# A change to a kernel

A Trainium2 kernel in raw Bass. Each change is traced through the code before it is run; then its result is given, and at the end why.

## The inputs

The reference program's inputs, by name, type and shape:

~~~text
x: float32 [16, 256, 256]
ctx_1024: float32 [16, 77, 256]
L0_attn_w_qkv: float32 [768, 256]
L0_attn_w_out: float32 [256, 256]
L0_attn_b_out: float32 [256]
L0_xattn_Wq: float32 [256, 256]
L0_xattn_bq: float32 [256]
L0_xattn_Wk: float32 [256, 256]
L0_xattn_bk: float32 [256]
L0_xattn_Wv: float32 [256, 256]
L0_xattn_bv: float32 [256]
L0_ffn_ln1_weight: float32 [256]
L0_ffn_ln1_bias: float32 [256]
L0_ffn_ln2_weight: float32 [256]
L0_ffn_ln2_bias: float32 [256]
L0_ffn_qkv_weight: float32 [384, 256]
L0_ffn_proj_weight: float32 [256, 256]
L0_ffn_router_weight: float32 [8, 256]
L0_ffn_moe_w1: float32 [8, 256, 512]
L0_ffn_moe_w2: float32 [8, 512, 256]
~~~

## The kernel

This version passes the check below. Parts that the changes do not touch are left out, as marked.

~~~python
from contextlib import ExitStack
import numpy as np
import concourse.bass as bass
from concourse import mybir
F32 = mybir.dt.float32
F32R = mybir.dt.float32r
BF16 = mybir.dt.bfloat16
I32 = mybir.dt.int32
U32 = mybir.dt.uint32
ALU = mybir.AluOpType
ACT = mybir.ActivationFunctionType
AX = mybir.AxisListType.X
P = 128
B, N, D = 16, 256, 256
TOKENS = B * N
C = D // P
T = N // P
HD = 16
CTX = 77
H, KV = 16, 4
REP = H // KV
NI = 4
SENDS = 3
GROUPS = TOKENS // P // NI
TILES = TOKENS // P
E, F = 8, 512
# ... lines 27 to 29 left out
MOE_TILES = 2 * TOKENS // P + E - 1
EPS = 1e-5
LOW = -1e38
BIG = 3.4028234663852886e38
class Steps:
    def __init__(self, eng, sem):
        self.eng, self.sem, self.base, self.n = eng, sem, 0, 0
    def mark(self, ins):
        ins.then_inc(self.sem, 1)
        self.n += 1
        return self.base + self.n
    def need(self, value):
        self.eng.wait_ge(self.sem, value)
    def need_apart(self, value):
        wait_apart(self.eng, self.sem, value)
    def chain(self, ins):
        self.need(self.mark(ins))
# ... lines 47 to 53 left out
def wait(eng, sem, value):
    if not isinstance(value, int) or value > 0:
        eng.wait_ge(sem, value)
def wait_apart(eng, sem, value):
    eng.wait_ge(sem, value)
    eng.nop(nofuse=True)
def bcast(ap, shape):
    return ap.to_broadcast(shape)
class Batch:
    def __init__(self, turn, par):
        self.turn, self.par, self.n = turn, par, turn * 2 + par
    def off(self, d):
        return Batch(self.turn + (self.par + d) // 2, (self.par + d) % 2)
    @property
    def there(self):
        return not isinstance(self.n, int) or 0 <= self.n < B
def upto(n):
    return min(n, B) if isinstance(n, int) else n
class Memory:
    def __init__(self, nc, stack, prefix):
        self.nc, self.stack, self.prefix = nc, stack, prefix
    def sb(self, name, shape, dt=F32):
        return self.stack.enter_context(self.nc.sbuf_tensor(f"{self.prefix}_{name}", shape, dt))
    def ps(self, name, shape):
        return self.stack.enter_context(self.nc.psum_tensor(f"{self.prefix}_{name}", shape, F32))
    def sem(self, name):
        return self.stack.enter_context(self.nc.semaphore(f"{self.prefix}_{name}"))
# ... lines 81 to 84 left out
        ins = nc.tensor.matmul(out, a_lo, b_hi, start=False, stop=(stop and i == len(pairs) - 1))
    return ins
def layer_norm_stats(steps, nc, rows, stats, mv, to_pool):
    k = rows.shape[1]
    for t in range(k):
        last = steps.mark(nc.vector.bn_stats(stats[:, t, :], rows[:, t, :]))
    steps.need_apart(last)
    for t in range(k):
        ins = nc.vector.bn_aggr(mv[:, t, :], stats[:, t, :])
        if t < k - 1:
            steps.mark(ins)
    ins.then_inc(to_pool, 1)
# ... lines 97 to 202 left out
def two_attentions(nc, mem_all, dram, const, kept, keep):
    with ExitStack() as stack:
# ... lines 205 to 208 left out
        resid, x2_out = keep["resid"], keep["x2_out"]
# ... lines 210 to 227 left out
        xv = m.sb("xv", [CTX, D])
        sc = m.sb("sc", [P, T, CTX])
        top = m.sb("top", [P, T])
        prob = m.sb("prob", [P, T, CTX])
# ... lines 232 to 243 stand in the diff
        p_kv = [m.ps(f"p_kv{t}", [P, 2 * D]) for t in range(T)]
        p_num = [m.ps("p_num_v", [P, 2 * D]), m.ps("p_num_p", [P, 2 * D])]
        p_v, p_p = p_num
        p_out = p_att = m.ps("p_out_att", [P, 2, D])
        p_o = m.ps("p_o", [P, T, D])
        x_t_in = kept["x_t_in"]
        x_tok_in, ctx_in = ([m.sem(f"{n}{i}") for i in range(2)] for n in ("x_tok_in", "ctx_in"))
        s_ready, var_ready, var_done, rstd_ready = (
            [m.sem(f"{n}{i}") for i in range(2)] for n in ("s_ready", "var_ready", "var_done", "rstd_ready"))
# ... lines 253 to 262 stand in the diff
            for j in repeat(B // 2 - 3):
                step(Batch(j + 2, 0))
                step(Batch(j + 2, 1))
            for b in range(B - 2, B + 3):
                step(Batch(b // 2, b % 2))
# ... lines 268 to 272 left out
        with nc.Block() as block:
            @block.sync
            def _(sp):
                def load_x_t(k):
                    wait(sp, x_split, k.n - 1)
                    sp.dma_start(x_t[k.par][:, :, :], dram["x_t"][:, :, bass.ds(k.n * N, N)]).then_inc(x_t_in[k.par], 16)
                def load_later_weights():
                    for name in ("ln1_w", "ln1_b", "ln2_w", "ln2_b"):
                        sp.dma_start(keep[name][:, :], dram[name]).then_inc(keep["weights_in"], 16)
                    for name in ("w_qkv2", "w_router"):
                        sp.dma_start(keep[name][:, :, :], dram[name]).then_inc(keep["weights_in"], 16)
                    for half in range(2):
                        sp.dma_start(keep["w_proj"][half * P // 2:(half + 1) * P // 2, :, :], dram["w_proj"])\
                          .then_inc(keep["weights_in"], 16)
                def load_experts(k):
                    sp.dma_start(keep["w1"][:, k.n:k.n + 1, :], dram["moe_w1_rows"][:, k.n:k.n + 1, :])\
                      .then_inc(keep["experts_in"], 16)
                    sp.dma_start(keep["w2"][:, 2 * k.n:2 * k.n + 2, :], dram["moe_w2_rows"][:, 2 * k.n:2 * k.n + 2, :])\
                      .then_inc(keep["experts_in"], 16)
                def load(k):
                    if k.off(2).there:
                        load_x_t(k.off(2))
                    wait(sp, s_ready[0], k.n - 1)
                    sp.dma_start(x_tok[k.par][:, :, :], dram["x_rows"][:, bass.ds(k.n * T, T), :])\
                      .then_inc(x_tok_in[k.par], 16)
                    wait(sp, v_mm, k.n - 1)
                    sp.dma_start(ctx_b[k.par][:, :, :], dram["ctx_t"][:, :, bass.ds(k.n * CTX, CTX)])\
                      .then_inc(ctx_in[k.par], 16)
# ... lines 301 to 317 stand in the diff
                    ins = nc.gpsimd.memset(v[i][:, :, :, P:P + 1], 1.0)
                ins.then_inc(ones_set, 1)
                pool.wait_ge(weights_in, 48)
                def root(which, turns):
                    wait_apart(pool, var_ready[which], turns)
                    nc.gpsimd.tensor_scalar(var[which][:, :], mv[which][:, :, 1], EPS, None, ALU.add).then_inc(var_done[which], 1)
                    pool.wait_ge(var_done[which], turns)
                    nc.gpsimd.tensor_tensor(rstd[which][:, :], var[which][:, :], const["minus_half"][:, 0:T], ALU.pow)\
                      .then_inc(rstd_ready[which], 1)
# ... lines 327 to 330 left out
                def step(k):
                    ahead, nxt, pre, old = k.off(2), k.off(1), k.off(-1), k.off(-2)
                    if pre.there:
                        root(0, pre.n + 1)
                        pool.wait_ge(x1_ready, pre.n + 1)
                        wait(pool, s_ready[1], pre.n - 1)
                        nc.gpsimd.tensor_tensor(x1_bv[pre.par][:, :, :], x1[pre.par][:, :, :],
                                                bcast(b_v[:, :].unsqueeze(1), [P, T, D]), ALU.add).then_inc(x1_bv_ready, 1)
                    if nxt.there:
                        pool.wait_ge(x_tok_in[nxt.par], nxt.turn * 16 + 16)
                        nc.gpsimd.tensor_tensor(x_tok[nxt.par][:, :, :], x_tok[nxt.par][:, :, :],
                                                bcast(b_out[:, :].unsqueeze(1), [P, T, D]), ALU.add).then_inc(bias_added, 1)
                    if ahead.there:
                        x_low(ahead)
                    if old.there:
                        root(1, old.n + 1)
                        pool.wait_ge(rstd_ready[1], old.n + 1)
# ... lines 348 to 353 stand in the diff
            def _(act):
                def q_features(k):
                    act.wait_ge(q_mm, k.n + 1)
# ... lines 357 to 359 left out
                def kv_features(k, t):
                    act.wait_ge(kv_mm, k.n * T + t + 1)
                    if t == 0:
                        wait(act, k_ready, k.n)
# ... lines 364 to 376 left out
                def x1_t_copy(k):
                    act.wait_ge(x1_t_mm, k.n + 1)
                    wait(act, s_mm, k.n)
                    nc.scalar.activation(x1_t[:, :, :], p_x1[:, :, :], ACT.Copy).then_inc(x1_t_ready, 1)
                def exponentials(k):
                    act.wait_ge(sc_ready, k.n + 1)
                    wait(act, p_t_mm, k.n)
                    for t in range(T):
                        nc.scalar.activation(prob[:, t, :], sc[:, t, :], ACT.Exp, bias=top[:, t:t + 1],
                                             accum_out=total[k.par][:, t:t + 1]).then_inc(exp_done, 1)
                def prob_t_copy(k):
                    act.wait_ge(p_t_mm, k.n + 1)
                    wait(act, o_mm, k.n)
                    nc.scalar.activation(prob_t[:, :, :], p_p[0:CTX, 0:T * P].rearrange("p (t n) -> p t n", t=T),
                                         ACT.Copy).then_inc(prob_t_ready, 1)
                def xv_copy(k):
                    act.wait_ge(v_mm, k.n + 1)
                    nc.scalar.activation(xv[:, :], p_v[0:CTX, 0:D], ACT.Copy).then_inc(xv_ready, 1)
                def normalise_and_store(k):
# ... lines 396 to 402 stand in the diff
                    ahead, nxt, pre, old, older = k.off(2), k.off(1), k.off(-1), k.off(-2), k.off(-3)
                    if old.there:
                        prob_t_copy(old)
                        xv_copy(old)
# ... lines 407 to 425 left out
            def _(dve):
                steps = Steps(dve, dve_step)
                def q_combine(k):
                    dve.wait_ge(q_exp, k.n + 1)
                    wait(dve, num_mm, k.n - 1)
                    nc.vector.scalar_tensor_tensor(q[k.par][:, :, :].rearrange("p c n -> p (c n)"), e_q[:, :], 1.0, r_q[:, :],
                                                   ALU.min, ALU.add).then_inc(q_ready, 1)
                def k_combine(n):
                    dve.wait_ge(kv_act, n.n * T + T)
                    wait(dve, sum_mm, n.n - 1)
                    nc.vector.scalar_tensor_tensor(k[n.par][:, :, :], e_k[:, :, :], 1.0, r_k[:, :, :],
                                                   ALU.min, ALU.add).then_inc(k_ready, 1)
# ... lines 438 to 449 left out
                def divide(n):
                    dve.wait_ge(num_mm, n.n + 1)
                    products = [p_num[t][:, 0:C * (P + P // HD)].rearrange("p (c e) -> p c e", c=C) for t in range(T)]
                    for t in range(T):
                        last = steps.mark(nc.vector.tensor_scalar(den[:, t, :].rearrange("p (c h) -> p c h", c=C),
# ... lines 455 to 511 left out
                def step(n):
                    nxt, pre, old = n.off(1), n.off(-1), n.off(-2)
# ... lines 514 to 535 left out
            def _(pe):
# ... lines 537 to 546 left out
                def project_kv(n, t):
                    wait(pe, kv_act, (n.n - 1) * T + t + 1)
                    rows = slice(t * P, (t + 1) * P)
# ... lines 550 to 581 left out
                def project_out(n):
                    pe.wait_ge(att_split, n.n + 1)
                    for t in range(T):
                        rows = slice(t * P, (t + 1) * P)
# ... lines 586 to 628 left out
                def step(n):
                    nxt, pre, old = n.off(1), n.off(-1), n.off(-2)
# ... lines 631 to 657 left out
class Banks:
    def __init__(self, m, name, banks, order):
        self.banks = [m.ps(f"{name}{i}", [P, 512]) for i in range(banks)]
        self.full = [m.sem(f"{name}_full{i}") for i in range(banks)]
        self.free = [m.sem(f"{name}_free{i}") for i in range(banks)]
# ... lines 663 to 668 left out
        bank, turn = self.turn(*what)
# ... lines 670 to 672 left out
        bank, turn = self.turn(*what)
# ... lines 674 to 679 left out
        bank, turn = self.turn(*what)
        eng.wait_ge(self.free[bank], turn + 1)
def send_rows(nc, dram, keep, g, tiles):
    for u in tiles:
        for k in range(2):
            nc.gpsimd.indirect_dma_start(
                out=dram["dispatched"], out_offset=bass.IndirectOffsetOnAxis(ap=keep["slot_u"][g % SENDS][:, u, k:k + 1], axis=0),
                in_=keep["xh2"][g % SENDS][:, u, :], in_offset=None).then_inc(keep["scattered"][g % SENDS], 16)
def batch_axis_attention(nc, mem_all, dram, const, keep):
    BLK = P // B
    HALF = P // 2
    with ExitStack() as stack:
        m = Memory(nc, stack, "ba")
# ... lines 693 to 703 stand in the diff
        k_diag = [m.sb(f"k_diag{i}", [P, 2, BLK, KV, B]) for i in range(2)]
        v_turned = m.sb("v_turned", [P, BLK, 2, KV, B])
        v_diag = [m.sb(f"v_diag{i}", [P, BLK, P]) for i in range(2)]
        prob = [m.sb(f"prob{i}", [P, 32, B]) for i in range(2)]
# ... lines 708 to 710 left out
        h_rows = m.sb("h_rows", [P, NI, D])
# ... lines 712 to 720 left out
        masked = m.sb("masked", [P, NI, 2, E])
        hot = m.sb("hot", [P, NI, 2, E])
        slot = m.sb("slot", [P, NI, 2])
        tokens = m.sb("tokens", [P, TILES])
# ... lines 725 to 731 stand in the diff
        for n in range(-2, GROUPS + 1):
            for what, g, parts in (("s", n, 2), ("kv", n + 1, 1), ("q", n + 1, 2), ("p", n, 2), ("x", n + 2, 2), ("o", n, 2),
                                   ("v", n + 1, 2), ("a", n, 2), ("h", n - 1, 2)):
# ... lines 735 to 741 stand in the diff
        with nc.Block() as block:
            @block.gpsimd
            def _(pool):
                done = s["pool_const"]
                nc.gpsimd.iota(experts[:, :], [[1, E]], base=0, channel_multiplier=0,
                               allow_small_or_imprecise_dtypes=True).then_inc(done, 1)
                nc.gpsimd.iota(segments[:, :], [[SEGMENT, E]], base=0, channel_multiplier=0,
                               allow_small_or_imprecise_dtypes=True).then_inc(done, 1)
                nc.gpsimd.memset(picked[:, NI, :], 0.0).then_inc(done, 1)
                nc.gpsimd.memset(count[:, :], 0.0).then_inc(done, 1)
                nc.gpsimd.memset(one_e[:, :], 1.0).then_inc(done, 1)
                nc.gpsimd.memset(tail[:, :, :], 0.0).then_inc(done, 1)
                nc.gpsimd.iota(tail_no[:, :], [[P, 2]], base=2 * TOKENS, channel_multiplier=1,
                               allow_small_or_imprecise_dtypes=True).then_inc(done, 1)
                nc.gpsimd.iota(tile_no[:, :], [[1, MOE_TILES]], base=0, channel_multiplier=0,
                               allow_small_or_imprecise_dtypes=True).then_inc(done, 1)
                nc.gpsimd.iota(tokens[:, :], [[1, TILES]], base=0, channel_multiplier=TILES,
                               allow_small_or_imprecise_dtypes=True).then_inc(done, 1)
                pool.wait_ge(done, 9)
# ... lines 761 to 788 stand in the diff
                pool.wait_ge(s["keep_done"], GROUPS * 2)
# ... lines 790 to 812 stand in the diff
                        nc.scalar.activation(out[:, c], bank[:, :], ACT.Identity, bias=bias[:, c:c + 1], scale=scale[:, c:c + 1])\
                          .then_inc(free, 1)
                def x_turned(g):
# ... lines 816 to 832 left out
                def exponential(g, i):
                    act.wait_ge(s["shift_done"], 2 * g + i + 1)
                    nc.scalar.activation(prob[i][:, :, :], prob[i][:, :, :], ACT.Exp).then_inc(s["exp_done"], 1)
# ... lines 836 to 882 left out
                        gates(n - 2)
                    if there(n - 1):
                        second_rows(n - 1)
# ... lines 886 to 907 stand in the diff
                    if g >= 2:
                        for i in range(2):
                            bank_of.wait_full(dve, "s", g - 2, i)
                    for ip in range(2):
                        src = bank[:, ip * P:(ip + 1) * P].rearrange("p (b t) -> p b t", b=BLK).unsqueeze(2)
                        ins = nc.vector.tensor_tensor(k_diag[g % 2][:, ip, :, :, :], bcast(src, [P, BLK, KV, B]),
                                                      bcast(own_kv[:, :].unsqueeze(1).unsqueeze(3), [P, BLK, KV, B]), ALU.mult)
                        if ip == 0:
                            steps.mark(ins)
                    ins.then_inc(s["k_ready"], 1)
                def values(g):
# ... lines 919 to 930 left out
                    dve.sem_inc(s["v_turned"], 1)
                def score_top(g, i):
# ... lines 933 to 937 left out
                    shifted_scores = steps.mark(nc.vector.tensor_tensor(
                        prob[i][:, :, :], scores, bcast(top[i][:, :].unsqueeze(2), [P, 32, B]), ALU.subtract))
                    steps.need(shifted_scores)
                    dve.sem_inc(free, 1)
                    dve.sem_inc(s["shift_done"], 1)
                def normalise_prob(g, i):
                    dve.wait_ge(s["exp_done"], 2 * g + i + 1)
                    steps.chain(nc.vector.tensor_reduce(total[i][:, :], prob[i][:, :, :], AX, ALU.add))
                    steps.chain(nc.vector.reciprocal(rec[i][:, :], total[i][:, :]))
                    nc.vector.tensor_tensor(prob[i][:, :, :], prob[i][:, :, :],
                                            bcast(rec[i][:, :].unsqueeze(2), [P, 32, B]), ALU.mult).then_inc(s["prob_ready"], 1)
                added = {}
                def add(g, i):
                    bank, free = bank_of.read(dve, "a", g, i)
# ... lines 952 to 958 stand in the diff
                    dve.sem_inc(s["h_ready"], 1)
                def route_pick(g):
                    if g == 0:
                        dve.wait_ge(s["pool_const"], 11)
                    dve.wait_ge(s["logits_mm"], g + 1)
                    steps.need_apart(steps.mark(nc.vector.tensor_copy(logits[:, :, :],
                                                                      p_r[:, 0:NI * E].rearrange("p (u e) -> p u e", e=E))))
                    for u in range(NI):
                        last = steps.mark(nc.vector.max(best[:, u, :], logits[:, u, :]))
                    steps.need_apart(last)
                    leader = best[:, :, 0:1]
                    wait(dve, s["slots_ready"], g)
                    steps.mark(nc.vector.tensor_tensor(shifted[:, :, 0:E], logits[:, :, :], bcast(leader, [P, NI, E]),
# ... lines 972 to 975 left out
                    for u in range(NI):
                        last = steps.mark(nc.vector.max_index(best_at[:, u, :], best[:, u, :], logits[:, u, :]))
                    steps.need(last)
                    rows = xh2[g % SENDS]
# ... lines 980 to 982 left out
                    for k in range(2):
                        last = steps.mark(nc.vector.tensor_tensor(hot[:, :, k, :], bcast(chosen[:, :, k:k + 1], [P, NI, E]),
# ... lines 985 to 988 left out
                def route_slots(g):
                    dve.wait_ge(s["gates_exp"], g + 1)
                    steps.chain(nc.vector.tensor_reduce(gate_sum[:, :], shifted[:, :, 0:E], AX, ALU.add))
                    steps.chain(nc.vector.reciprocal(gate_rec[:, :], gate_sum[:, :]))
                    steps.mark(nc.vector.tensor_tensor(xh2[g % SENDS][:, :, D + 3:D + 5], shifted[:, :, E:E + 2],
                                                       bcast(gate_rec[:, :].unsqueeze(2), [P, NI, 2]), ALU.mult))
                    dve.wait_ge(s["place_mm"], g + 1)
                    places = p_r[:, NI * E:(2 * NI + 1) * E].rearrange("p (u e) -> p u e", e=E)
                    steps.chain(nc.vector.tensor_tensor(place[:, :, :], places[:, 0:NI, :],
                                                        bcast(count[:, :].unsqueeze(1), [P, NI, E]), ALU.add))
                    steps.mark(nc.vector.tensor_tensor(count[:, :], places[:, NI, :], count[:, :], ALU.add))
                    steps.chain(nc.vector.tensor_tensor(place[:, :, :], place[:, :, :],
                                                        bcast(segments[:, :].unsqueeze(1), [P, NI, E]), ALU.add))
                    steps.chain(nc.vector.tensor_tensor(masked[:, :, :, :], bcast(place[:, :, :].unsqueeze(2), [P, NI, 2, E]),
                                                        hot[:, :, :, :], ALU.mult))
# ... lines 1004 to 1011 stand in the diff
                        normalise_prob(n, 0)
                        normalise_prob(n, 1)
                    if there(n + 1):
                        keys(n + 1)
                        values(n + 1)
                    if there(n - 1) and n < GROUPS:
# ... lines 1018 to 1025 stand in the diff
                        if n == GROUPS - 1:
                            second_statistics(n)
                    if there(n - 2):
                        route_slots(n - 2)
                dve.wait_ge(s["keep_done"], GROUPS * 2)
            @block.tensor
            def _(pe):
                ident = const["identity"]
                pe.wait_ge(keep["weights_in"], 128)
                def turn_rows(g, what, ready, rows):
                    pe.wait_ge(ready, g + 1)
# ... lines 1037 to 1058 left out
                def scores(g):
                    pe.wait_ge(s["k_ready"], g + 1)
# ... lines 1061 to 1078 left out
                def turn_prob(g, i):
                    pe.wait_ge(s["prob_ready"], 2 * g + i + 1)
# ... lines 1081 to 1085 left out
                def turn_values(g):
                    pe.wait_ge(s["v_turned"], g + 1)
# ... lines 1088 to 1158 left out
def experts(nc, mem_all, dram, const, keep):
    with ExitStack() as stack:
        m = Memory(nc, stack, "ex")
        count, experts, segments, one_e, tile_no = (keep[n] for n in ("count", "experts", "segments", "one_e", "tile_no"))
        n_tiles, up_to, before = m.sb("n_tiles", [P, E]), m.sb("up_to", [P, E]), m.sb("before", [P, E])
# ... lines 1164 to 1167 left out
        wide, hot_t = m.sb("wide", [P, MOE_TILES, E]), m.sb("hot_t", [P, MOE_TILES, E])
# ... lines 1169 to 1191 left out
        s = {n: m.sem(n) for n in names}
        xm_in = [m.sem(f"xm_in{i}") for i in range(2)]
        ym_out = [m.sem(f"ym_out{i}") for i in range(2)]
# ... lines 1195 to 1199 left out
        TURNS = [(0, 2), (2, 2)] + [(first, WIDEST) for first in range(4, TILES - 4, WIDEST)] + [(TILES - 4, 2), (TILES - 2, 2)]
# ... lines 1201 to 1205 left out
        var_ready, var_done, rstd_ready, shift_ready, out_ready = (
            m.sem(n) for n in ("var_ready", "var_done", "rstd_ready", "shift_ready", "out_ready"))
        y_in = [m.sem(f"y_in{i}") for i in range(DEPTH)]
        out_stored = [m.sem(f"out_stored{i}") for i in range(2)]
        def end_sync(sp):
            for par in range(2):
                sp.wait_ge(ym_out[par], 16 * (LAST // 2 + 1 - par))
            for j, (first, wide) in enumerate(TURNS):
                i = j % DEPTH
                wait(sp, out_ready, j - DEPTH + 1)
# ... lines 1216 to 1218 left out
        def end_pool(pool):
            for j, (first, wide) in enumerate(TURNS):
                par = j % 2
                wait_apart(pool, var_ready, j + 1)
                wait(pool, shift_ready, j - 1)
# ... lines 1224 to 1227 left out
                nc.gpsimd.tensor_tensor(en_rstd[par][:, 0:wide], en_var[par][:, 0:wide], const["minus_half"][:, 0:wide], ALU.pow)\
                  .then_inc(rstd_ready, 1)
        def end_vector(dve, steps):
            V = nc.vector
            def move_mean(j):
                par, wide = j % 2, TURNS[j][1]
                dve.wait_ge(rstd_ready, j + 1)
                wait(dve, out_ready, j - 1)
                V.scalar_tensor_tensor(en_shift[par][:, 0:wide], en_mv[par][:, 0:wide, 0], -1.0, en_rstd[par][:, 0:wide],
                                       ALU.mult, ALU.mult).then_inc(shift_ready, 1)
            for j, (first, wide) in enumerate(TURNS):
                i, par = j % DEPTH, j % 2
# ... lines 1240 to 1246 stand in the diff
                    move_mean(j - 1)
            move_mean(len(TURNS) - 1)
        def end_scalar(act):
            for j, (first, wide) in enumerate(TURNS):
                i, par = j % DEPTH, j % 2
                act.wait_ge(shift_ready, j + 1)
                wait(act, out_stored[par], j // 2 * 16)
                for t in range(wide):
                    ins = nc.scalar.activation(out_rows[:, par, t, :], y_rows[:, i, 0, t, :], ACT.Identity,
                                               bias=en_shift[par][:, t:t + 1], scale=en_rstd[par][:, t:t + 1])
                ins.then_inc(out_ready, 1)
                act.wait_ge(out_ready, j + 1)
                act.dma_start(dram["out_group"][:, :, first:first + wide, :], out_rows[:, par, 0:wide, :])\
# ... lines 1260 to 1276 left out
        with nc.Block() as block:
            @block.sync
            def _(sp):
                sp.wait_ge(s["tails_ready"], 1)
                with sp.Fori(0, E) as e:
                    row = sp.value_load(tail_i[0:1, bass.ds(e, 1)], min_val=0, max_val=E * SEGMENT - 2 * P)
                    sp.dma_start(dram["dispatched"][bass.ds(row, 2 * P), :].rearrange("(t p) d -> p t d", p=P),
                                 keep["tail"][:, :, :]).then_inc(s["tails_out"], 16)
                sp.wait_ge(s["tails_out"], 16 * E)
                for i in range(SENDS):
                    sp.wait_ge(keep["scattered"][i], (GROUPS + SENDS - 1 - i) // SENDS * NI * 2 * 16)
                sp.wait_ge(s["table_ready"], 1)
                def load(t, par):
                    row = sp.value_load(first_i[0:1, bass.ds(t, 1)], min_val=0, max_val=E * SEGMENT - P)
                    wait(sp, s["x_mm"], t - 1)
                    wait(sp, s["token_ready"], t - 1)
                    sp.dma_start(xm[par][:, :], dram["dispatched"][bass.ds(row, P), :]).then_inc(xm_in[par], 16)
# ... lines 1294 to 1317 left out
            def _(act):
# ... lines 1319 to 1325 left out
                def x_copy(t, par):
                    act.wait_ge(s["x_mm"], t + 1)
                    wait(act, s["x_split"], t - 1)
                    for c in range(C):
                        ins = nc.scalar.activation(xm_t[par][:, c, :], p_x[:, c, :], ACT.Identity,
                                                   bias=keep["ln2_b"][:, c:c + 1], scale=keep["ln2_w"][:, c:c + 1])
# ... lines 1332 to 1341 left out
                def first(turn, t, par):
# ... lines 1343 to 1356 left out
            def _(dve):
                V = nc.vector
                steps = Steps(dve, s["dve_step"])
# ... lines 1360 to 1426 left out
                def first(turn, t, par):
# ... lines 1428 to 1451 left out
            def _(pe):
# ... lines 1453 to 1486 left out
                def first(turn, t, par):
# ... lines 1488 to 1510 left out
def constants(nc, m, dram):
    const = {
        "identity": m.sb("identity", [P, P]),
        "head_mask": m.sb("head_mask", [P, 8]),
        "minus_half": m.sb("minus_half", [P, NI]),
# ... lines 1516 to 1523 left out
    step, dve_step = m.sem("const_step"), m.sem("const_dve_step")
    with nc.Block() as block:
        @block.gpsimd
        def _(pool):
            nc.gpsimd.memset(identity[:, :], 0.0).then_inc(step, 1)
            nc.gpsimd.memset(head_mask[:, :], 1.0).then_inc(step, 1)
            nc.gpsimd.memset(const["minus_half"][:, :], -0.5).then_inc(step, 1)
            nc.gpsimd.memset(prefix[:, :], 1.0).then_inc(step, 1)
            nc.gpsimd.memset(const["ones"][:, :], 1.0).then_inc(step, 1)
# ... lines 1533 to 1559 left out
def decoder_kernel(nc, dram):
    with ExitStack() as stack:
# ... lines 1562 to 1564 left out
        rows = "(t p) d -> p t d"
        dram = dict(dram)
        dram["x_rows"] = dram["x"].rearrange(rows, p=P)
        dram["moe_w1_rows"] = dram["moe_w1"].rearrange("p e c f -> p (e c) f")
        dram["moe_w2_rows"] = dram["moe_w2"].rearrange("p e k h -> p (e k) h")
        dram["dispatched"] = scratch("dispatched", [E * SEGMENT, ROW])
        dram["results"] = scratch("results", [2 * TOKENS + 2 * P, D])
        dram["results_of"] = [dram["results"][k * TOKENS:(k + 1) * TOKENS, :].rearrange("(p i) d -> p i d", p=P)
# ... lines 1573 to 1579 stand in the diff
        keep |= {name: m.sb(name, [P, C]) for name in ("ln1_w", "ln1_b", "ln2_w", "ln2_b")}
        with ExitStack() as attention_stack:
            n = Memory(nc, attention_stack, "shared")
            kept = {"w_qkv_hi": n.sb("w_qkv_hi", [P, C, 3 * D], F32R), "w_qkv_lo": n.sb("w_qkv_lo", [P, C, 3 * D], F32R),
                    "w_out_hi": n.sb("w_out_hi", [P, C, D], F32R), "w_out_lo": n.sb("w_out_lo", [P, C, D], F32R),
                    "w_v": n.sb("w_v", [P, C, D]),
                    "x_t": [n.sb(f"x_t{i}", [P, C, N]) for i in range(2)], "x_t_in": [n.sem(f"x_t_in{i}") for i in range(2)],
                    "b_out": n.sb("b_out", [P, D]), "b_v": n.sb("b_v", [P, D]), "qk": n.sb("qk", [P, C, B * CTX]),
                    "k_bias": n.sb("k_bias", [P, B * CTX]), "weights_in": n.sem("weights_in")}
            context_keys(nc, m, dram, const, kept)
            two_attentions(nc, m, dram, const, kept, keep)
        keep |= {
            "xh2": [m.sb(f"xh2{i}", [P, NI, ROW]) for i in range(SENDS)],
# ... lines 1593 to 1599 left out
            "scattered": [m.sem(f"scattered{i}") for i in range(SENDS)],
# ... lines 1601 to 1650 left out
~~~

## The check

Each version is built for the chip and then run in the instruction-level simulator with its race detector on. The run must end, and the outputs must be finite and agree with the reference within bounds. A version can fail by a data race, a semaphore race, a deadlock, NaN or inf, wrong values, a read of memory that it has not written, or a refusal by the build. The simulator fills memory that was never written with NaN and refuses most reads of bytes that still belong to an earlier tile.

## Change 1, to the kernel above

~~~diff
--- before.py
+++ after.py
@@ -232,12 +232,13 @@
         total = [m.sb(f"total{i}", [P, T]) for i in range(2)]
         total_rec = m.sb("total_rec", [P, T])
         prob_t = m.sb("prob_t", [CTX, T, P])
-        x2 = [m.sb(f"x2_{i}", [P, T, D]) for i in range(2)]
+        x2 = [m.sb(f"x2_{i}", [P, T, D + 1]) for i in range(2)]
         s = [m.sb(f"s{i}", [P, T, D]) for i in range(2)]
         stats = [m.sb(f"stats{i}", [P, T, 6]) for i in range(2)]
         mv = [m.sb(f"mv{i}", [P, T, 2]) for i in range(2)]
         var = [m.sb(f"var{i}", [P, T]) for i in range(2)]
         scaled_mean, shift = m.sb("scaled_mean", [P, T]), m.sb("shift", [P, T])
+        own_var = m.sb("own_var", [P, T])
         rstd = [m.sb(f"rstd{i}", [P, T]) for i in range(2)]
         p_sum = p_x1 = m.ps("p_sum_x1", [P, C, N])
         p_q = p_s = m.ps("p_q_s", [P, C, N])
@@ -253,10 +254,10 @@
         (ones_set, q_mm, kv_mm, sum_mm, num_mm, out_mm, q_exp, kv_act, att_mm, q_ready, k_ready, diag_ready, att_ready, att_high, att_split, x_high,
          x_split,
          bias_added, x1_ready, x1_bv_ready, x1_t_mm, s_mm, p_t_mm, v_mm, o_mm, x1_t_ready, sc_ready, exp_done,
-         prob_t_ready, xv_ready, x2_ready, mean_scaled, shift_ready, dve_step) = (m.sem(n) for n in (
+         prob_t_ready, xv_ready, x2_ready, mean_scaled, shift_ready, own_var_step, x2_scale_ready, dve_step) = (m.sem(n) for n in (
              "ones_set", "q_mm", "kv_mm", "sum_mm", "num_mm", "out_mm", "q_exp", "kv_act", "att_mm", "q_ready", "k_ready",
              "diag_ready", "att_ready", "att_high", "att_split", "x_high", "x_split", "bias_added", "x1_ready", "x1_bv_ready", "x1_t_mm", "s_mm", "p_t_mm", "v_mm",
-             "o_mm", "x1_t_ready", "sc_ready", "exp_done", "prob_t_ready", "xv_ready", "x2_ready", "mean_scaled", "shift_ready", "dve_step"))
+             "o_mm", "x1_t_ready", "sc_ready", "exp_done", "prob_t_ready", "xv_ready", "x2_ready", "mean_scaled", "shift_ready", "own_var_step", "x2_scale_ready", "dve_step"))
         def pipeline(step, repeat):
             for b in range(-1, 4):
                 step(Batch(b // 2, b % 2))
@@ -301,17 +302,19 @@
                     load_experts(k)
                 def place_rows(k):
                     sp.wait_ge(x2_ready, k.n + 1)
+                    sp.wait_ge(x2_scale_ready, k.n + 1)
                     for t in range(T):
                         eighths = slice(t * P // T + k.n, (t + 1) * P // T, B)
                         sp.dma_start(resid[eighths, :, :], x2[k.par][:, t, :]).then_inc(x2_out[k.par], 16)
                 load(Batch(0, 0))
                 load(Batch(0, 1))
                 load_later_weights()
-                for n in range(2, B + 3):
+                BEHIND = 5
+                for n in range(2, B + BEHIND):
                     if n < B:
                         load(Batch(n // 2, n % 2))
-                    if n >= 3:
-                        place_rows(Batch((n - 3) // 2, (n - 3) % 2))
+                    if n >= BEHIND:
+                        place_rows(Batch((n - BEHIND) // 2, (n - BEHIND) % 2))
             @block.gpsimd
             def _(pool):
                 for i in range(2):
@@ -348,6 +351,16 @@
                         nc.gpsimd.tensor_tensor(scaled_mean[:, :], mv[1][:, :, 0], rstd[1][:, :], ALU.mult).then_inc(mean_scaled, 1)
                         wait_apart(pool, mean_scaled, old.n + 1)
                         nc.gpsimd.tensor_scalar(shift[:, :], scaled_mean[:, :], -1.0, None, ALU.mult).then_inc(shift_ready, 1)
+                        done = old.n * 3
+                        nc.gpsimd.tensor_tensor(own_var[:, :], mv[1][:, :, 1], rstd[1][:, :], ALU.mult).then_inc(own_var_step, 1)
+                        pool.wait_ge(own_var_step, done + 1)
+                        nc.gpsimd.tensor_tensor(own_var[:, :], own_var[:, :], rstd[1][:, :], ALU.mult).then_inc(own_var_step, 1)
+                        wait_apart(pool, own_var_step, done + 2)
+                        nc.gpsimd.tensor_scalar(own_var[:, :], own_var[:, :], EPS, None, ALU.add).then_inc(own_var_step, 1)
+                        pool.wait_ge(own_var_step, done + 3)
+                        wait(pool, x2_out[old.par], old.turn * T * 16)
+                        nc.gpsimd.tensor_tensor(x2[old.par][:, :, D], own_var[:, :], const["minus_half"][:, 0:T], ALU.pow)\
+                          .then_inc(x2_scale_ready, 1)
                 x_low(Batch(0, 0))
                 pipeline(step, plain_repeat(pool))
             @block.scalar
@@ -396,7 +409,7 @@
                     wait(act, x2_out[k.par], k.turn * T * 16)
                     act.wait_ge(shift_ready, k.n + 1)
                     for t in range(T):
-                        ins = nc.scalar.activation(x2[k.par][:, t, :], s[1][:, t, :], ACT.Identity,
+                        ins = nc.scalar.activation(x2[k.par][:, t, 0:D], s[1][:, t, :], ACT.Identity,
                                                    bias=shift[:, t:t + 1], scale=rstd[1][:, t:t + 1])
                     ins.then_inc(x2_ready, 1)
                 def step(k):
@@ -693,11 +706,9 @@
         w_qkv, w_proj, w_router, ln1_w, ln1_b, ln2_w, ln2_b = (
             keep[n] for n in ("w_qkv2", "w_proj", "w_router", "ln1_w", "ln1_b", "ln2_w", "ln2_b"))
         prefix, ones, ident_b, hidden_keys, own_kv = (const[n] for n in ("prefix", "ones", "ident_b", "hidden_keys", "own_kv"))
-        stats_x, stats_h = m.sb("stats_x", [P, NI, 6]), m.sb("stats_h", [P, NI, 6])
-        mv_x, mv_h = m.sb("mv_x", [P, NI, 2]), m.sb("mv_h", [P, NI, 2])
+        stats_h, mv_h = m.sb("stats_h", [P, NI, 6]), m.sb("mv_h", [P, NI, 2])
         var, mean = m.sb("var", [P, NI]), m.sb("mean", [P, NI])
-        rstd_x, rstd_h = m.sb("rstd_x", [P, NI]), m.sb("rstd_h", [P, NI])
-        shift_x, shift_h = m.sb("shift_x", [P, NI]), m.sb("shift_h", [P, NI])
+        rstd_h, shift_h = m.sb("rstd_h", [P, NI]), m.sb("shift_h", [P, NI])
         xh1 = m.sb("xh1", [P, NI, D])
         xn_t = m.sb("xn_t", [P, C, NI * P])
         q_t = [m.sb(f"q_t{i}", [P, 2, BLK, REP, B]) for i in range(2)]
@@ -725,7 +736,7 @@
         tail_no = m.sb("tail_no", [P, 2])
         xh2, slot_u, count, experts, segments, one_e, tile_no, tail = (
             keep[n] for n in ("xh2", "slot_u", "count", "experts", "segments", "one_e", "tile_no", "tail"))
-        resid = keep["resid"]
+        resid, x2_out = keep["resid"], keep["x2_out"]
         def there(g):
             return 0 <= g < GROUPS
         order = []
@@ -735,7 +746,7 @@
                 order += [(what, g, i) for i in range(parts) if there(g)]
         bank_of = Banks(m, "bank", 7, order)
         p_r = m.ps("p_r", [P, 512])
-        names = ("pool_const x_var h_var x_rstd h_rstd xh1_ready k_ready v_turned shift_done exp_done prob_ready "
+        names = ("pool_const h_var h_rstd xh1_ready k_ready v_turned shift_done exp_done prob_ready "
                  "h_ready keep_done xh2_ready logits_mm shifted_ready gates_exp picked_ready place_mm slots_ready "
                  "pool_step dve_step").split()
         s = {n: m.sem(n) for n in names}
@@ -761,28 +772,26 @@
                 nc.gpsimd.memset(tail[:, :, D + 1:D + 3], -1.0).then_inc(done, 1)
                 nc.gpsimd.tensor_copy(tail[:, :, D:D + 1], tail_no[:, :].unsqueeze(2)).then_inc(done, 1)
                 steps = Steps(pool, s["pool_step"])
-                def root(which, g, mv, rstd, shift):
-                    wait_apart(pool, s[f"{which}_var"], g + 1)
-                    steps.chain(nc.gpsimd.tensor_scalar(var[:, :], mv[:, :, 1], EPS, None, ALU.add))
-                    wait(pool, s["xh1_ready" if which == "x" else "xh2_ready"], g)
-                    steps.chain(nc.gpsimd.tensor_tensor(rstd[:, :], var[:, :], const["minus_half"][:, :], ALU.pow))
-                    steps.chain(nc.gpsimd.tensor_tensor(mean[:, :], mv[:, :, 0], rstd[:, :], ALU.mult))
-                    nc.gpsimd.tensor_scalar(shift[:, :], mean[:, :], -1.0, None, ALU.mult).then_inc(s[f"{which}_rstd"], 1)
+                def root(g):
+                    wait_apart(pool, s["h_var"], g + 1)
+                    steps.chain(nc.gpsimd.tensor_scalar(var[:, :], mv_h[:, :, 1], EPS, None, ALU.add))
+                    wait(pool, s["xh2_ready"], g)
+                    steps.chain(nc.gpsimd.tensor_tensor(rstd_h[:, :], var[:, :], const["minus_half"][:, :], ALU.pow))
+                    steps.chain(nc.gpsimd.tensor_tensor(mean[:, :], mv_h[:, :, 0], rstd_h[:, :], ALU.mult))
+                    nc.gpsimd.tensor_scalar(shift_h[:, :], mean[:, :], -1.0, None, ALU.mult).then_inc(s["h_rstd"], 1)
                 def scatter(g, tiles):
                     wait_apart(pool, s["slots_ready"], g + 1)
                     send_rows(nc, dram, keep, g, tiles)
                 def residual(g):
                     pool.wait_ge(s["h_ready"], 2 * g + 2)
                     for i in range(2):
-                        rows = resid[:, g * NI + 2 * i:g * NI + 2 * i + 2, :]
+                        rows = resid[:, g * NI + 2 * i:g * NI + 2 * i + 2, 0:D]
                         nc.gpsimd.tensor_tensor(rows, rows, h_rows[:, 2 * i:2 * i + 2, :], ALU.add).then_inc(s["keep_done"], 1)
-                for n in range(-2, GROUPS + 2):
-                    if there(n + 2):
-                        root("x", n + 2, mv_x, rstd_x, shift_x)
+                for n in range(1, GROUPS + 2):
                     if there(n - 3) and n < GROUPS:
                         scatter(n - 3, range(0, 3))
                     if there(n - 1):
-                        root("h", n - 1, mv_h, rstd_h, shift_h)
+                        root(n - 1)
                         residual(n - 1)
                     if there(n - 3):
                         scatter(n - 3, range(3 if n < GROUPS else 0, NI))
@@ -790,23 +799,26 @@
             @block.scalar
             def _(act):
                 act.wait_ge(keep["weights_in"], 128)
-                def normalise(g, which, rows, out, rstd, shift, ready):
-                    act.wait_ge(s[f"{which}_rstd"], g + 1)
-                    for u in range(NI):
-                        ins = nc.scalar.activation(out[:, u, 0:D], rows(u), ACT.Identity, bias=shift[:, u:u + 1],
-                                                   scale=rstd[:, u:u + 1])
-                    ins.then_inc(ready, 1)
+                for par in range(2):
+                    act.wait_ge(x2_out[par], B // 2 * T * 16)
                 def first_rows(g):
                     if g >= 1:
                         for c in range(C):
                             bank_of.wait_full(act, "x", g - 1, c)
-                    normalise(g, "x", lambda u: resid[:, g * NI + u, :], xh1, rstd_x, shift_x, s["xh1_ready"])
+                    for u in range(NI):
+                        rows = resid[:, g * NI + u, :]
+                        ins = nc.scalar.activation(xh1[:, u, :], rows[:, 0:D], ACT.Identity, scale=rows[:, D:D + 1])
+                    ins.then_inc(s["xh1_ready"], 1)
                 def second_rows(g):
                     wait(act, keep["scattered"][g % SENDS], g // SENDS * NI * 2 * 16)
                     if g >= SENDS:
                         for c in range(C):
                             bank_of.wait_full(act, "h", g - SENDS, c)
-                    normalise(g, "h", lambda u: h_rows[:, u, :], xh2[g % SENDS], rstd_h, shift_h, s["xh2_ready"])
+                    act.wait_ge(s["h_rstd"], g + 1)
+                    for u in range(NI):
+                        ins = nc.scalar.activation(xh2[g % SENDS][:, u, 0:D], h_rows[:, u, :], ACT.Identity,
+                                                   bias=shift_h[:, u:u + 1], scale=rstd_h[:, u:u + 1])
+                    ins.then_inc(s["xh2_ready"], 1)
                 def turned(g, what, out, scale, bias, ready):
                     for c in range(C):
                         bank, free = bank_of.read(act, what, g, c)
@@ -886,22 +898,10 @@
             @block.vector
             def _(dve):
                 steps = Steps(dve, s["dve_step"])
-                def statistics(rows, stats, mv, ready):
-                    for u in range(NI):
-                        last = steps.mark(nc.vector.bn_stats(stats[:, u, :], rows(u)))
-                    steps.need_apart(last)
-                    for u in range(NI):
-                        ins = nc.vector.bn_aggr(mv[:, u, :], stats[:, u, :])
-                        if u < NI - 1:
-                            steps.mark(ins)
-                    ins.then_inc(ready, 1)
-                def first_statistics(g):
-                    wait(dve, s["x_rstd"], g)
-                    statistics(lambda u: resid[:, g * NI + u, :], stats_x, mv_x, s["x_var"])
                 def second_statistics(g):
                     wait(dve, s["h_rstd"], g)
                     steps.need(added[g])
-                    statistics(lambda u: h_rows[:, u, :], stats_h, mv_h, s["h_var"])
+                    layer_norm_stats(steps, nc, h_rows, stats_h, mv_h, s["h_var"])
                 def keys(g):
                     bank_of.wait_full(dve, "kv", g, 0)
                     bank = bank_of.banks[bank_of.turn("kv", g, 0)[0]]
@@ -952,7 +952,7 @@
                     wait(dve, s["keep_done"], 2 * g)
                     wait(dve, s["xh2_ready"], g)
                     h = h_rows[:, :, :].rearrange("p (y i) d -> p y i d", i=2)[:, :, i, :]
-                    x = resid[:, g * NI:(g + 1) * NI, :].rearrange("p (y i) d -> p y i d", i=2)[:, :, i, :]
+                    x = resid[:, g * NI:(g + 1) * NI, 0:D].rearrange("p (y i) d -> p y i d", i=2)[:, :, i, :]
                     added[g] = steps.mark(nc.vector.tensor_tensor(h, bank[:, :].rearrange("p (y d) -> p y d", y=2), x, ALU.add))
                     steps.need(added[g])
                     dve.sem_inc(free, 1)
@@ -1004,8 +1004,8 @@
                     steps.chain(nc.vector.tensor_reduce(slot[:, :, :], masked[:, :, :, :], AX, ALU.add))
                     nc.vector.tensor_copy(slot_u[g % SENDS][:, :, :], slot[:, :, :]).then_inc(s["slots_ready"], 1)
                 for par in range(2):
-                    dve.wait_ge(keep["x2_out"][par], B // 2 * T * 16)
-                for n in range(-3, GROUPS + 2):
+                    dve.wait_ge(x2_out[par], B // 2 * T * 16)
+                for n in range(-1, GROUPS + 2):
                     if there(n):
                         score_top(n, 0)
                         score_top(n, 1)
@@ -1018,8 +1018,6 @@
                         second_statistics(n - 1)
                     if there(n - 2):
                         route_pick(n - 2)
-                    if there(n + 3):
-                        first_statistics(n + 3)
                     if there(n):
                         add(n, 0)
                         add(n, 1)
@@ -1240,7 +1238,7 @@
                 rows, more = y_rows[:, i, 0, 0:wide, :], y_rows[:, i, 1, 0:wide, :]
                 dve.wait_ge(y_in[i], (j // DEPTH + 1) * 32)
                 steps.chain(V.tensor_tensor(rows, rows, more, ALU.add))
-                steps.chain(V.tensor_tensor(rows, rows, keep["resid"][:, first:first + wide, :], ALU.add))
+                steps.chain(V.tensor_tensor(rows, rows, keep["resid"][:, first:first + wide, 0:D], ALU.add))
                 wait(dve, shift_ready, j - 1)
                 layer_norm_stats(steps, nc, rows, en_stats[par], en_mv[par], var_ready)
                 if j > 0:
@@ -1573,7 +1571,7 @@
                               for k in range(2)]
         dram["out_group"] = dram["out"].rearrange("(t b i) d -> b t i d", t=B, b=P // B)
         const = constants(nc, m, dram)
-        keep = {"resid": m.sb("resid", [P, TILES, D]), "x2_out": [m.sem(f"x2_out{i}") for i in range(2)],
+        keep = {"resid": m.sb("resid", [P, TILES, D + 1]), "x2_out": [m.sem(f"x2_out{i}") for i in range(2)],
                 "w1": m.sb("w1", [P, E * C, F]), "w2": m.sb("w2", [P, E * K4, D]), "experts_in": m.sem("experts_in"),
                 "w_qkv2": m.sb("w_qkv2", [P, C, (REP + 2) * KV * HD]),
                 "w_proj": m.sb("w_proj", [P, REP, D]), "w_router": m.sb("w_router", [P, C, E]), "weights_in": m.sem("weights_in")}
~~~

### Trace

1. The hunks, in order.
- x2[i] grows to [P,T,257]; own_var [P,T] is new.
- Semaphores own_var_step and x2_scale_ready are added.
- place_rows waits on x2_scale_ready too, and trails by 5 instead of 3 (n runs 2..20).
- Pool gains four operations on mv[1], rstd[1], own_var and x2[..., D], with a wait on x2_out.
- normalise_and_store writes only columns 0:D.
- batch_axis_attention drops stats_x, mv_x, rstd_x, shift_x, x_var and x_rstd. root and residual are specialised, and Pool's loop starts at 1.
- first_rows scales by resid column D, and Activation waits on x2_out itself.
- The DVE loop starts at -1, with first_statistics gone.
- Reads of resid take 0:D; resid grows to 257 columns.

2. Is the arithmetic right? x2 is s normalised, so its mean is zero and its variance is var·rstd². Pool forms mv·rstd, then ·rstd, then +EPS, then the power -0.5 into column D. first_rows uses that as scale with no bias, which replaces rstd_x and shift_x. The value agrees with layer normalisation.

3. Shapes and operands. Batch n, half t: `slice(t * P // T + k.n, (t + 1) * P // T, B)` gives 4 partitions. 4·32·257 elements equal 128·257 from x2[:, t, :]. All new Pool operands are fp32 in SBUF; PSUM is not touched. The scale `rows[:, D:D + 1]` is a [128,1] operand, which ScalarE accepts. resid grows by 128 bytes per partition, x2 by 16, own_var by 8; the total cannot be formed from the printed lines.

4. Who writes column D before it is read? Pool's power writes x2[par][:, :, D] and raises x2_scale_ready. `sp.wait_ge(x2_scale_ready, k.n + 1)` stands before the DMA, beside x2_ready for columns 0:D. Each is raised once per batch, so batch 0 needs 1 and batch 15 needs 16. Overwriting column D for batch 2 waits for x2_out[0] ≥ 1·2·16 = 32, which is batch 0's two stores. That closes both directions.

5. Removed waits in the second block. first_rows lost x_rstd, through which it had inherited arrival of resid. The added loop waits on both x2_out for 8·2·16 = 256, which is all the stores of each parity. Pool's residual writes follow h_ready, which DVE raises after the same wait. `range(-1, ...)` still reaches keys(0) at n = -1; trips -3 and -2 held only statistics. Pool's first work, root(0), is at n = 1. These close.

6. Can the new Pool wait on x2_out stall? Pool step 4 (old = 2) needs place_rows(0), issued at sp n = 5 after load(5). That load needs x_split ≥ 6 for x_t(7), s_ready[0] ≥ 4 and v_mm ≥ 4. Batch 5's x_low belongs to Pool step 3. s_ready[0] for batch 3 precedes Pool's root(0,3) in step 4. v_mm for batch 3 is read by xv_copy(old) at the head of Activation step 5. The order inside PE's steps is left out, so whether PE reaches v_mm(3) before needing Pool step 5 cannot be read. Activation's xv_copy(old) comes first in its step, which suggests it does. This remains a possibility only.

7. Does the later placing block the loads? place_rows(n-5) needs Activation step n-2, where older = n-5, and Pool step n-3. Those steps use rows loaded by load(n-1) at most, so load(n+1) is not needed for them. At the tail, n = 20 places batch 15. No cycle here.

8. Lifetime of mv[1]. The list is `mv = [... for i in range(2)]`, but root indexes it by `which`, so mv[1] is one buffer for all batches. Before the change, Pool's reads ended with `scaled_mean`, whose completion raises mean_scaled; shift_ready follows after a wait on it. A release by shift_ready, or by x2_ready behind it, was then enough. Now `nc.gpsimd.tensor_tensor(own_var[:, :], mv[1][:, :, 1], rstd[1][:, :], ALU.mult)` reads mv[1] after the shift instruction. Which signal tells DVE that this read is done?

9. The read raises own_var_step; the chain's end raises x2_scale_ready. Both names are new, so no untouched DVE line can wait on them, and the diff alters no DVE line in two_attentions. The printed waits on them are Pool's own and sp's. The DVE lines that write mv[1] are left out, but they cannot name either signal.

10. Could some other Pool signal, raised later, order it? In a middle trip, Pool step 8 reads mv[1] for batch 6; step 9 then begins with root(0, 8), which raises rstd_ready[0]. DVE may wait on that before writing mv[1] for batch 7, so middle trips could be covered. At the tail, Pool step 16 has pre = 15 and old = 14: root(0,15), x1_bv(15), root(1,14), shift(14), then the own_var reads. Step 17 has pre = 16, nxt = 18 and ahead = 19, none there. It goes straight to root(1,15), whose first line is `wait_apart(pool, var_ready[which], turns)` with 16. var_ready[1] reaches 16 only after DVE's bn_aggr has written mv[1] for batch 15. So between the read for batch 14 and that write, Pool raises only own_var_step and x2_scale_ready.

11. Could it go through sp? x2_scale_ready ≥ 15 releases place_rows(14), which raises x2_out[0]. Activation's `wait(act, x2_out[k.par], k.turn * T * 16)` for batch 14 asks for 224, which is batch 12's level; for batch 15 it asks for x2_out[1], and runs only after shift_ready(15). The final 256 waits are in the next block. None precedes bn_aggr(15).

12. Does engine timing order it? The Trainium skill's overview states that engines run in parallel and synchronise only through semaphores, and that unsynchronised access to the same memory is a hazard. Earlier Pool signals, such as shift_ready(14), fire on their own instruction's completion and cover no later read. Pool probably reads well before DVE finishes batch 15, so values would likely stay right, but nothing orders the pair.

13. Other new reuse: own_var and rstd[1] are written only by Pool, with waits along the chain; rstd[1] is next written by root(1) after own_var_step has been waited to done+3. These are sound.

14. Weighing: Pool's read of mv[1] for batch 14 against DVE's write for batch 15 has no ordering edge on any printed line, and the hidden lines cannot wait on the new signals. The stall of step 6 is only possible. The likeliest failure is the detector reporting this data race; a pass would need it not to flag a pair that is far apart in time.

Verdict before the run: it fails with a data race (chance of passing: 30 in 100).

### Result

The version failed with a data race.

~~~text
RaceCondition: Single-core race (core 0)
WRITE(at_mv1) without proper synchronization with prior op READ(at_mv1) which is Pool instruction #215, but this WRITE is only synchronized with Pool instructions through #214.
Prior Instruction I-748 :  PL TensorTensor out=[dt.float32@at_own_var_set:[[2, 128], [1, 2]]] in=[dt.float32@at_mv1_set+1:[[4, 128], [2, 2]], dt.float32@at_rstd1_set:[[2, 128], [1, 2]]] op=AluOpType.mult  update:S[at_own_var_step]++1
Current Instruction I-1689 : DVE BNStatsAggregate out=[dt.float32@at_mv1_set:[[4, 128], [1, 2]]] in=[dt.float32@at_stats1_set:[[12, 128], [1, 6]]]  update:S[at_dve_step]++1
~~~

## Trying a fix

Steps 8 to 10 found it: Pool's #215 reads `mv[1]`, while DVE's write is covered only through #214, the `shift` instruction directly before. The read must complete before `shift_ready` can rise; moving it ahead keeps the release that DVE's covering through #214 likely rests on.

~~~diff
--- before.py
+++ after.py
@@ -349,10 +349,10 @@
                         root(1, old.n + 1)
                         pool.wait_ge(rstd_ready[1], old.n + 1)
+                        done = old.n * 3
+                        nc.gpsimd.tensor_tensor(own_var[:, :], mv[1][:, :, 1], rstd[1][:, :], ALU.mult).then_inc(own_var_step, 1)
                         nc.gpsimd.tensor_tensor(scaled_mean[:, :], mv[1][:, :, 0], rstd[1][:, :], ALU.mult).then_inc(mean_scaled, 1)
+                        pool.wait_ge(own_var_step, done + 1)
                         wait_apart(pool, mean_scaled, old.n + 1)
                         nc.gpsimd.tensor_scalar(shift[:, :], scaled_mean[:, :], -1.0, None, ALU.mult).then_inc(shift_ready, 1)
-                        done = old.n * 3
-                        nc.gpsimd.tensor_tensor(own_var[:, :], mv[1][:, :, 1], rstd[1][:, :], ALU.mult).then_inc(own_var_step, 1)
-                        pool.wait_ge(own_var_step, done + 1)
                         nc.gpsimd.tensor_tensor(own_var[:, :], own_var[:, :], rstd[1][:, :], ALU.mult).then_inc(own_var_step, 1)
                         wait_apart(pool, own_var_step, done + 2)
~~~

Both reads of `mv[1]` now complete before the `shift` instruction is issued, so any release through `shift_ready` covers them. The counts stay at three for `own_var_step` and one for `shift_ready` per batch, and no buffer or cross-engine wait is added. The second product still follows the wait for the first. A fault in the second block, hidden by this early stop, remains possible; its printed waits close, so passing is likely. Chance of passing: 85 in 100.

The patched version passed the check.

The run confirms that completing the `own_var` read before `shift` removes the reported race; the patched version was not run on a chip. It cures the fault, for what the failing version left unordered is now ordered. It gives up some overlap: `shift`, and Activation's work behind `shift_ready`, now follow one more Pool product. That DVE's order rests on `shift_ready` remains likely, its lines being left out.

## Why change 1 failed

The deciding rule, from the message, is that DVE is ordered only after Pool instructions up to the one whose signal it has followed. Before the change, the last read of `mv[1]` was `scaled_mean`, which Pool waited on before `shift`.

By the Trainium skill's overview, unsynchronised access to the same memory is a real hazard. A late read on a chip would give a wrong scale column; the failing version was not run there.

The trace in hindsight. The trace's forecast was right. Step 8 decided it by asking which signal tells DVE that the added read of `mv[1]` is finished; step 9 showed that the new names cannot be it. Recounted: 8·2·16 = 256, 7·2·16 = 224, and n = 20 places batch 15. Two details are false, and neither changes the verdict. Step 11 says that Activation's `x2_out` wait for batch 15 runs only after shift_ready(15), but in the printed lines it stands before `act.wait_ge(shift_ready, k.n + 1)`; it asks x2_out[1] for 224, which is batch 13's level, so it still does not cover the read for batch 14. Step 6 says that xv_copy(old) comes first in Activation's step, but `prob_t_copy(old)` stands before it. The message does not say which batch raced, so step 10's tail pair (14 against 15) is not confirmed, and its "middle trips could be covered" rests on left-out DVE lines. Step 6's order inside PE was a guess at left-out lines; the patched version keeps the same `x2_out` waits and its run ended, so that stall did not occur in the simulator.

To carry over. When an added instruction reads a buffer that another engine reuses, check that the signal releasing the buffer is raised by that read or by something ordered after its completion, not by an instruction issued before it.
